# A change to a kernel

A Trainium2 kernel in Tile. Each change is traced through the code before it is run; then its result is given, and at the end why.

## The inputs

From the reference program:

~~~python
kernel_name = 'mk_audio_tower_d1_tok_aud1d512_400009'
~~~

The reference program's inputs, by name, type and shape:

~~~text
x: float32 [32, 160000]
L0_attn_W_Q: float32 [8, 512, 64]
L0_attn_W_K: float32 [8, 512, 64]
L0_attn_W_V: float32 [8, 512, 64]
L0_attn_W_G: float32 [512, 512]
L0_attn_W_O: float32 [512, 512]
L0_attn_gn_weight: float32 [512]
L0_attn_gn_bias: float32 [512]
L0_ffn_W: float32 [256, 512]
L0_ffn_B_param: float32 [256, 512]
L0_ffn_attn_cos: float32 [256, 512]
L0_ffn_attn_sin: float32 [256, 512]
L0_ffn_proj_cos_w: float32 [512, 256]
L0_ffn_proj_sin_w: float32 [512, 256]
~~~

## The kernel

This version passes the check below.

~~~python
import heapq
import math
from contextlib import ExitStack
import numpy as np
import concourse.bass as bass
import concourse.tile as tile
from concourse import mybir
from concourse._compat import with_exitstack
from concourse.masks import make_identity
F32 = mybir.dt.float32
I32 = mybir.dt.int32
I16 = mybir.dt.int16
AF = mybir.ActivationFunctionType
ALU = mybir.AluOpType
AX = mybir.AxisListType
PSUM = bass.MemoryType.PSUM
DRAM = bass.MemoryType.DRAM
P = 128
HOP = 512
H, DH = 8, 64
NF = 256
LUT = 4096
NC4 = HOP // P
EPS = 1e-5
SHARE = dict(rows=5.0, copy=2.5, norm=11.0, turn=0.7, rotary=4.2, scores=6.4, exps=1.5, head=3.5,
             pair=0.8, gate=3.5, silu=0.8, group=7.0, affine=5.0)
TIMES = dict(rows=3, copy=5, norm=2, turn=4, rotary=4, scores=4, exps=1, head=8, pair=4, gate=1,
             silu=1, group=1, affine=1)
WHOLE = sum(SHARE[k] * TIMES[k] for k in SHARE)
RING = 8
UNITS = 32
SLOT = 24
HALF = SLOT // 2
STARTS = (0, 2, 4, *range(6, 35))
AFF = -999.8
SLACK, PATIENT, QUICK = 800.0, 18000, (2, 32)
FROM, TO, LEAD, NARROW = -900.0, -899.0, 8.0, 2
NT = 3
TWO_PI32 = float(np.float32(2.0 * np.pi))
ANG = TWO_PI32 / LUT
PI32 = TWO_PI32 / 2.0
TO_IDX = float(np.float32(LUT / (2.0 * np.pi)))
RSQRT_SEED = 0x5F3759DF
DMA_NS = 500.0
class Plan:
    WAIT = 300.0
    LAND = 2500.0
    OWN = 0.8
    def __init__(self):
        self.ops = []
        self.other = {}
        self.wait = []
        self.slack = self.WAIT
    def add(self, key, eng, dur, fn, r=(), w=(), other=None):
        if other:
            self.other[len(self.ops)] = other
        self.wait.append(self.slack)
        self.ops.append((key, eng, dur, fn, tuple(r), tuple(w)))
    def named(self, name):
        return {x for o in self.ops for x in (*o[4], *o[5]) if x[0] == name}
    def lend(self, t, e, at, free, ready, coming):
        if ready["ACT"] or free["ACT"] > t or (coming["ACT"] and coming["ACT"][0][0] <= t):
            return None
        while coming["DVE"] and coming["DVE"][0][0] <= t:
            _, i = heapq.heappop(coming["DVE"])
            heapq.heappush(ready["DVE"], (self.ops[i][0], i))
        held = sorted(ready["DVE"])[int(free["DVE"] <= t):]
        for o in sorted((o for o in held if o[1] in self.other),
                        key=lambda o: (self.other[o[1]][0] > self.ops[o[1]][2], o)):
            if True:
                start = max(free["ACT"], at[o[1]])
                if coming["ACT"] and coming["ACT"][0][0] < start + self.OWN * self.other[o[1]][0]:
                    continue
                ready["DVE"].remove(o)
                heapq.heapify(ready["DVE"])
                return o[1], start
        return None
    def emit(self):
        ops = self.ops
        after = [[] for _ in ops]
        count = [0] * len(ops)
        writer, readers = {}, {}
        for i, (_, _, _, _, r, w) in enumerate(ops):
            before = set()
            for x in r:
                if x in writer:
                    before.add(writer[x])
            for x in w:
                if x in writer:
                    before.add(writer[x])
                before.update(readers.get(x, ()))
            before.discard(i)
            for b in before:
                after[b].append(i)
            count[i] = len(before)
            for x in r:
                readers.setdefault(x, []).append(i)
            for x in w:
                writer[x] = i
                readers[x] = []
        at = [0.0] * len(ops)
        free, ready, coming = {}, {}, {}
        for _, eng, _, _, _, _ in ops:
            free.setdefault(eng, 0.0)
            ready.setdefault(eng, [])
            coming.setdefault(eng, [])
        for i, n in enumerate(count):
            if n == 0:
                heapq.heappush(coming[ops[i][1]], (0.0, i))
        left = len(ops)
        while left:
            best = None
            for e in free:
                if ready[e]:
                    t = free[e]
                elif coming[e]:
                    t = max(free[e], coming[e][0][0])
                else:
                    continue
                if best is None or t < best[0]:
                    best = (t, e)
            t, e = best
            lent = self.lend(t, e, at, free, ready, coming)
            if lent:
                i, t = lent
                e = "ACT"
                dur, fn = self.other[i]
            else:
                while coming[e] and coming[e][0][0] <= t:
                    _, i = heapq.heappop(coming[e])
                    heapq.heappush(ready[e], (ops[i][0], i))
                _, i = heapq.heappop(ready[e])
                _, _, dur, fn, _, _ = ops[i]
            fn()
            free[e] = t + dur
            end = t + dur + (self.LAND if e == "SP" else 0.0)
            left -= 1
            for j in after[i]:
                same = ops[j][1] == e and e != "SP"
                at[j] = max(at[j], end + (0.0 if same else self.wait[i]))
                count[j] -= 1
                if count[j] == 0:
                    heapq.heappush(coming[ops[j][1]], (at[j], j))
        return max(free.values())
@with_exitstack
def tile_audio_tower(ctx: ExitStack, tc: tile.TileContext, t: dict, out: bass.AP):
    nc = tc.nc
    n_seq, S = t["frames"].shape[0], t["frames"].shape[3]
    STEP = (S - 1) // NT
    N = S - STEP * (NT - 1)
    assert STEP + 1 == N <= P
    ROW0 = [i * STEP for i in range(NT)]
    N_X, N_IX, N_TRIG, N_HOT, N_PA = 2, 5, 5, 4, 4
    const = ctx.enter_context(tc.tile_pool(name="const", bufs=1))
    psum = ctx.enter_context(tc.tile_pool(name="psum", bufs=1, space=PSUM))
    dram = ctx.enter_context(tc.tile_pool(name="dram", bufs=1, space=DRAM))
    ident = const.tile([P, P], F32, name="ident")
    make_identity(nc, ident)
    xT_d = dram.tile([P, NC4, n_seq * S], F32, name="xT_d")
    sums_d = dram.tile([NF // UNITS, 2, n_seq, UNITS, S], F32, name="sums_d")
    f_d = dram.tile([NF // UNITS, P, 2, NC4, UNITS], F32, name="f_d")
    wv_d = dram.tile([NC4, P, HOP], F32, name="wv_d")
    h_d = dram.tile([n_seq, S, HOP], F32, name="h_d")
    class Buffers:
        def __init__(self, name, pool, psum, n_rows=2):
            self.name = name
            self.n_ring = 0
            self.n_rows = n_rows
            self.rows_of = [(name, "h", g) for g in range(H // 2)]
            self.probs = [(name, "prob", a) for a in range(H)]
            def sb(key, *shape):
                return pool.tile([P, *shape], F32, name=f"{name}_{key}")
            self.ring = [sb(f"ring{i}", HOP) for i in range(n_rows)]
            self.u = sb("u", NC4, S)
            self.dec = [
                self.u[:, 2 * i : 2 * i + 2, :].rearrange("p c s -> p (c s)")[
                    :, : STEP * (NT - 1) + S] for i in range(2)]
            self.qk = [self.u[:, 2 * i : 2 * i + 2, :] for i in range(2)]
            self.h = sb("h", NT, HOP)
            flat = self.h.rearrange("p i d -> p (i d)")
            self.v = flat.rearrange("p (g j d) -> p j g d", g=NC4, j=NT)
            self.yT = flat.rearrange("p (g s) -> p g s", g=NC4)[:, :, :S]
            self.xnT = sb("xnT", NC4, S)
            self.prob = sb("prob", H, NT, S)
            wide = self.prob.rearrange("p a b s -> p (a b s)")
            self.wide = wide
            self.table, self.turn = (
                wide[:, a * NT * S : a * NT * S + 4 * S].rearrange("p (i s) -> p i s", s=S)
                for a in (H - 4, H - 2))
            self.raw = wide[:, H * NT * S - 2 * S :].rearrange("p (i s) -> p i s", s=S)
            self.room = self.probs[:3]
            self.hres = wide[:, : NT * HOP].rearrange("p (i d) -> p i d", d=HOP)
            self.sqT = wide[:, : NC4 * S].rearrange("p (c s) -> p c s", s=S)
            k = NC4 * S
            self.rT = wide[:H, k : k + S]
            self.of_head = wide[:, k + S : k + S + NC4 * H].rearrange("p (c h) -> p c h", h=H)
            k += S + NC4 * H
            self.head_w = wide[:H, k : k + NC4 * P].rearrange("p (c d) -> p c d", d=P)
            self.mx = [sb(f"mx{i}", 2) for i in range(2)]
            for key in ("sm", "gv", "gr", "gu"):
                setattr(self, key, sb(key, NT, H))
            self.st = sb("st", NT, nc.vector.BN_STATS_DIM)
            self.mv = sb("mv", NT, 2)
            for key in ("lv", "lr", "lu"):
                setattr(self, key, sb(key, NT))
            self.W = psum.tile([P, 4, 512], F32, name=f"{name}_W")
            self.sets = [self]
        def k(self, key, *i):
            return (self.name, key, *i)
        def banks(self, *i):
            return [self.k("W", x) for x in i]
        def every(self, key, n):
            return [self.k(key, x) for x in range(n)]
        def load(self, plan, key, src, r=()):
            i = self.n_ring % self.n_rows
            self.n_ring += 1
            plan.add(key, "SP", DMA_NS, lambda: nc.sync.dma_start(self.ring[i], src), r,
                     (self.k("ring", i),))
            return i
    def copy(plan, key, eng, n, dst, src, r, w):
        if eng == "ACT":
            plan.add(key, eng, 220 + 0.833 * n, lambda: nc.scalar.copy(dst, src), r, w)
        else:
            plan.add(key, eng, 160 + 1.042 * n, lambda: nc.vector.tensor_copy(dst, src), r, w,
                     (220 + 0.833 * n, lambda: nc.scalar.copy(dst, src)))
    def rsqrt(plan, key, val, r, u, kv, kr, ku, early):
        def seed():
            nc.vector.tensor_scalar(
                u.bitcast(I32), val.bitcast(I32), 1, None, ALU.logical_shift_right
            )
            nc.vector.tensor_scalar(
                r.bitcast(I32), u.bitcast(I32), -1.0, float(RSQRT_SEED), ALU.mult, ALU.add
            )
        def newton():
            for _ in range(3):
                nc.vector.scalar_tensor_tensor(u, r, -0.5, r, ALU.mult, ALU.mult)
                nc.vector.tensor_tensor(u, u, val, ALU.mult)
                nc.vector.scalar_tensor_tensor(r, u, 1.5, r, ALU.add, ALU.mult)
        def patient():
            for _ in range(3):
                nc.gpsimd.tensor_tensor(u, r, r, ALU.mult)
                nc.gpsimd.tensor_tensor(u, u, val, ALU.mult)
                nc.gpsimd.tensor_scalar(u, u, -0.5, 1.5, ALU.mult, ALU.add)
                nc.gpsimd.tensor_tensor(r, r, u, ALU.mult)
        plan.add(key, "DVE", 400, seed, (kv,), (kr, ku))
        if early:
            plan.add(key, "DVE", 1600, newton, (kv,), (kr, ku))
        else:
            plan.add(key, "POOL", PATIENT, patient, (kv,), (kr, ku))
    def layernorm(plan, key, x, early):
        for i in range(NT):
            def stats(i=i):
                nc.vector.bn_stats(x.st[:N, i, :], x.h[:N, i, :])
                nc.vector.bn_aggr(x.mv[:N, i, :], x.st[:N, i, :])
            plan.add(key, "DVE", 850, stats, x.rows_of, (x.k("mv", i),))
        plan.add(
            key, "DVE", 200,
            lambda: nc.vector.tensor_scalar(x.lv[:N], x.mv[:N, :, 1], 1.0, EPS, ALU.mult, ALU.add),
            x.every("mv", NT), (x.k("lv"),),
        )
        rsqrt(plan, key, x.lv[:N], x.lr[:N], x.lu[:N], x.k("lv"), x.k("lr"), x.k("lu"),
              early)
        for i in range(NT):
            plan.add(
                key, "DVE", 490,
                lambda i=i: nc.vector.tensor_scalar(
                    x.h[:N, i, :], x.h[:N, i, :], x.mv[:N, i, 0:1], x.lr[:N, i : i + 1],
                    ALU.subtract, ALU.mult,
                ),
                (x.k("mv", i), x.k("lr")), x.rows_of,
            )
    def transposed(plan, key, x):
        for c in range(NC4):
            def go(c=c):
                for i in range(NT):
                    nc.tensor.transpose(
                        x.W[:, c, ROW0[i] : ROW0[i] + N], x.h[:N, i, c * P : (c + 1) * P],
                        ident[:N, :N],
                    )
            plan.add(key, "PE", 400, go, x.rows_of, x.banks(c))
    def rows(plan, key, x, lhsT, src, r, order=range(NT), src_r=(), banks=(0, 1, 2)):
        for c in range(NC4):
            k = x.load(plan, key, src[c], src_r)
            for to, i in zip(banks, order):
                plan.add(
                    key, "PE", 970,
                    lambda c=c, i=i, k=k, to=to: nc.tensor.matmul(
                        x.W[:N, to, :], lhsT[:, c, ROW0[i] : ROW0[i] + N], x.ring[k],
                        start=(c == 0), stop=(c == NC4 - 1)
                    ),
                    (*r, x.k("ring", k)), x.banks(to),
                )
    def columns(plan, key, x, bank, src, y=None):
        y = y or x
        k = x.load(plan, key, src)
        w = x.ring[k].rearrange("p (c n) -> p c n", n=P)
        for c in range(NC4):
            plan.add(
                key, "PE", 600,
                lambda c=c: nc.tensor.matmul(y.W[:, bank, :S], w[:, c, :], x.xnT[:, c, :],
                                             start=(c == 0), stop=(c == NC4 - 1)),
                (x.k("xnT"), x.k("ring", k)), y.banks(bank),
            )
    def attention(plan, keys, sq, x, eng, swap_m=None, early=False, quick=False):
        done = [0.0]
        plan.slack = plan.WAIT if early else SLACK
        def step(stage=None):
            if stage:
                done[0] += SHARE[stage]
            return keys(done[0] / WHOLE)
        def residual(key, load):
            for i in range(NT):
                f0 = 1 if i and not load else 0
                d, s = h_d[sq, ROW0[i] + f0 : ROW0[i] + N, :], x.h[f0:N, i, :]
                if load:
                    plan.add(key, "SP", DMA_NS, lambda d=d, s=s: nc.sync.dma_start(s, d),
                             (("h_d", sq),), x.rows_of)
                else:
                    plan.add(key, "SP", DMA_NS, lambda d=d, s=s: nc.sync.dma_start(d, s),
                             x.rows_of, (("h_d", sq),))
        hs, probs, room, us = x.rows_of, x.probs, x.room, x.every("u", 2)
        W3 = x.W[:N, :NT, :]
        plan.add(step(), "SP", DMA_NS, lambda: nc.sync.dma_start(x.u, t["frames"][sq]), (), us)
        rows(plan, step("rows"), x, x.u, t["dct"], us)
        copy(plan, step("copy"), eng, NT * HOP, x.h[:N], W3, x.banks(0, 1, 2), hs)
        residual(step(), False)
        layernorm(plan, step("norm"), x, early or quick)
        transposed(plan, step("turn"), x)
        copy(plan, step("copy"), eng, NC4 * S, x.xnT, x.W[:, :, :S], x.banks(0, 1, 2, 3), (x.k("xnT"),))
        rows(plan, step("rows"), x, x.xnT, wv_d, (x.k("xnT"),), range(NT - 1, -1, -1),
             ("wv_d",))
        copy(plan, step("copy"), eng, NT * HOP, x.v[:N], W3.rearrange("n j (g d) -> n j g d", d=P),
             x.banks(0, 1, 2), hs)
        plan.add(step(), "POOL", 4000, lambda: nc.gpsimd.memset(x.v[0:1, : NT - 1], 0.0), (), hs)
        plan.add(step(), "SP", DMA_NS, lambda: nc.sync.dma_start(x.table, t["turn_qk"]),
                 (), probs[-4:-2])
        def rotary(g):
            key = step("rotary")
            y = x.sets[g % len(x.sets)]
            qk, kq = x.qk[g % 2], x.k("u", g % 2)
            columns(plan, key, x, 0, t["wq"][g], y)
            columns(plan, key, x, 1, t["wk"][g], y)
            if swap_m is None:
                columns(plan, key, x, 2, t["wq_s"][g], y)
                columns(plan, key, x, 3, t["wk_s"][g], y)
            else:
                copy(plan, key, eng, 2 * S, x.raw, y.W[:, 0:2, :S], y.banks(0, 1), probs[-1:])
                for i in range(2):
                    plan.add(key, "PE", 600,
                             lambda i=i: nc.tensor.matmul(y.W[:, 2 + i, :S], swap_m, x.raw[:, i, :],
                                                          start=True, stop=True),
                             probs[-1:], y.banks(2 + i))
            plan.add(key, "DVE", 1500,
                     lambda: nc.vector.tensor_tensor(x.turn, y.W[:, :, :S], x.table, ALU.mult),
                     (*probs[-4:-2], *y.banks(0, 1, 2, 3)), probs[-2:])
            plan.add(key, "DVE", 870,
                     lambda: nc.vector.tensor_tensor(
                         qk, x.turn[:, 0:2], x.turn[:, 2:4], ALU.add),
                     probs[-2:], (kq,))
        def scores(g):
            key = step("scores")
            qk, kq = x.qk[g % 2], x.k("u", g % 2)
            for i in range(NT):
                z = (g * NT + i) % (2 * len(x.sets))
                b, y = z % 2 * 2, x.sets[z // 2]
                m, km = x.mx[(g * NT + i) % 2], x.k("mx", (g * NT + i) % 2)
                def go(i=i, b=b, y=y):
                    for a in range(2):
                        nc.tensor.matmul(
                            y.W[:N, b + a, :S], qk[a * DH : a * DH + DH, 0, ROW0[i] : ROW0[i] + N],
                            qk[a * DH : a * DH + DH, 1, :], start=True, stop=True)
                plan.add(key, "PE", 690, go, (kq,), y.banks(b, b + 1))
                plan.add(key, "DVE", 800,
                         lambda b=b, m=m, y=y: nc.vector.tensor_reduce(
                             m[:N], y.W[:N, b : b + 2, :S], AX.X, ALU.max),
                         y.banks(b, b + 1), (km,))
                plan.add(key, "DVE", 810,
                         lambda i=i, b=b, m=m, y=y: nc.vector.tensor_tensor(
                             x.prob[:N, 2 * g : 2 * g + 2, i, :], y.W[:N, b : b + 2, :S],
                             m[:N].unsqueeze(2).to_broadcast((N, 2, S)), ALU.subtract),
                         (km, *y.banks(b, b + 1)), probs[2 * g : 2 * g + 2])
        for half in range(2):
            for g in (2 * half, 2 * half + 1):
                rotary(g)
            for g in (2 * half, 2 * half + 1):
                scores(g)
        key = step("exps")
        for a0 in (0, H // 2):
            def exps(a0=a0):
                if eng == "DVE":
                    nc.scalar.activation(x.prob[:N, a0 : a0 + H // 2], x.prob[:N, a0 : a0 + H // 2],
                                         AF.Exp)
                for a in range(a0, a0 + H // 2):
                    for i in range(NT if eng == "ACT" else 0):
                        nc.scalar.activation(x.prob[:N, a, i, :], x.prob[:N, a, i, :], AF.Exp,
                                             accum_out=x.sm[:N, i, a : a + 1])
                if a0:
                    nc.scalar.activation(x.lu[:1, 0:1], x.lu[:1, 0:1], AF.Silu)
            plan.add(-1e9 if a0 else key, "ACT", 1400 + (7700 if eng == "ACT" else 3350), exps,
                     probs[a0 : a0 + H // 2] if early else probs if not a0 else (),
                     [*probs[a0 : a0 + H // 2], x.k("sm", a0), x.k("lu")])
        if eng == "DVE":
            for a in range(0, H, 2):
                plan.add(step(), "DVE", 2080,
                         lambda a=a: nc.vector.tensor_reduce(
                             x.sm[:N, :, a : a + 2].rearrange("p i h -> p h i"),
                             x.prob[:N, a : a + 2], AX.X, ALU.add),
                         probs[a : a + 2], (x.k("sm", a // 4 * 4),))
        for hd in range(H):
            key = step("head")
            a, d = hd, hd % 2
            y, y3 = x.sets[-1 - hd % len(x.sets)], x.sets[hd // 2 % len(x.sets)]
            plan.add(key, "SP", DMA_NS,
                     lambda hd=hd, d=d: nc.sync.dma_start(x.dec[d], t["decay"][hd]),
                     (), (us[d],))
            for jj in range(NT):
                j = NT - 1 - jj
                def go(a=a, jj=jj, j=j, y=y):
                    for i in range(NT):
                        nc.tensor.transpose(
                            y.W[:N, jj, ROW0[i] : ROW0[i] + N],
                            x.prob[:N, a, i, ROW0[j] : ROW0[j] + N], ident[:N, :N],
                        )
                plan.add(key, "PE", 400, go, (probs[a],), y.banks(jj))
            def decayed(a=a, d=d, y=y):
                window = x.dec[d][:N].rearrange("p (a s) -> p a s", a=1)
                w3 = bass.AP(
                    tensor=window.tensor, offset=window.offset,
                    ap=[list(window.ap[0]), [STEP, NT], [1, S]],
                )
                nc.vector.tensor_tensor(x.prob[:N, a], y.W[:N, :NT, :S], w3, ALU.mult)
            plan.add(key, "DVE", 1150, decayed, (us[d], *y.banks(0, 1, 2)),
                     (probs[a],))
            if hd % 2 == 0:
                continue
            for jj in range(NT):
                def go(g=hd // 2, jj=jj, y3=y3):
                    for b in range(2):
                        nc.tensor.matmul(
                            y3.W[b * DH : (b + 1) * DH, 3, :S],
                            x.v[:N, jj, g, b * DH : (b + 1) * DH],
                            x.prob[:N, 2 * g + b, jj, :], start=(jj == 0), stop=(jj == NT - 1))
                plan.add(key, "PE", 650, go, (*probs[hd - 1 : hd + 1], hs[hd // 2]), y3.banks(3))
            plan.add(step("pair"), "DVE", 550,
                     lambda g=hd // 2, y3=y3: nc.vector.tensor_copy(x.yT[:, g, :], y3.W[:, 3, :S]),
                     y3.banks(3), (hs[hd // 2],),
                     (450, lambda g=hd // 2, y3=y3: nc.scalar.copy(x.yT[:, g, :], y3.W[:, 3, :S])))
        key = step("gate")
        y = x.sets[-1]
        for g in range(NC4):
            columns(plan, key, x, g, t["wg"][g], y)
        plan.add(step("silu"), "ACT", 1270,
                 lambda y=y: nc.scalar.activation(x.u, y.W[:, :, :S], AF.Silu),
                 y.banks(0, 1, 2, 3), us)
        key = step("group")
        def tables():
            nc.sync.dma_start(x.of_head, t["of_head"])
            nc.sync.dma_start(x.head_w, t["head_w"])
        plan.add(key, "SP", 2 * DMA_NS, tables, (), (room[2],))
        if eng == "ACT":
            plan.add(key, "ACT", 1300,
                     lambda: nc.scalar.activation(x.sqT, x.yT, AF.Square), hs, room[:2])
        else:
            plan.add(key, "DVE", 1460,
                     lambda: nc.vector.tensor_tensor(x.sqT, x.yT, x.yT, ALU.mult), hs, room[:2],
                     (1240, lambda: nc.scalar.activation(x.sqT, x.yT, AF.Square)))
        for i in range(NT):
            def sums(i=i):
                for c in range(NC4):
                    nc.tensor.matmul(x.W[:N, 0, i * H : (i + 1) * H],
                                     x.sqT[:, c, ROW0[i] : ROW0[i] + N], x.of_head[:, c, :],
                                     start=(c == 0), stop=(c == NC4 - 1))
            plan.add(key, "PE", 820, sums, room, x.banks(0))
        def variance():
            f = lambda tl: tl[:N].rearrange("p i h -> p (i h)")
            nc.vector.scalar_tensor_tensor(f(x.gv), f(x.sm), EPS, f(x.sm), ALU.mult, ALU.mult)
            nc.vector.scalar_tensor_tensor(
                f(x.gv), x.W[:N, 0, : NT * H], 1.0 / DH, f(x.gv), ALU.mult, ALU.add)
        plan.add(key, "DVE", 480, variance, (x.k("sm", 0), x.k("sm", 4), *x.banks(0)), (x.k("gv"),))
        rsqrt(plan, key, x.gv[:N], x.gr[:N], x.gu[:N], x.k("gv"), x.k("gr"), x.k("gu"),
              early or quick)
        def factors():
            for i in range(NT):
                nc.tensor.transpose(x.W[:H, 1, ROW0[i] : ROW0[i] + N], x.gr[:N, i, :], ident[:N, :N])
        plan.add(step("turn"), "PE", 400, factors, (x.k("gr"),), x.banks(1))
        plan.add(step(), "DVE", 500,
                 lambda: nc.vector.tensor_copy(x.rT, x.W[:H, 1, :S]), x.banks(1), (room[1],))
        key = step("turn")
        for c in range(NC4):
            plan.add(key, "PE", 610,
                     lambda c=c: nc.tensor.matmul(x.W[:, c, :S], x.head_w[:, c, :], x.rT,
                                                  start=True, stop=True),
                     room[1:], x.banks(c))
        key = step("affine")
        plan.add(key, "DVE", 1460,
                 lambda: nc.vector.tensor_tensor(x.sqT, x.yT, x.W[:, :, :S], ALU.mult),
                 (*hs, *x.banks(0, 1, 2, 3)), room[:2])
        residual(step(), True)
        for c in range(NC4):
            plan.add(key, "DVE", 530,
                     lambda c=c: nc.vector.scalar_tensor_tensor(
                         x.u[:, c, :], x.sqT[:, c, :], gnb[:, c : c + 1], x.u[:, c, :],
                         ALU.add, ALU.mult),
                     room[:2], us)
        rows(plan, step("rows"), x, x.u, t["wo"], us)
        plan.add(step("copy"), "DVE", 1760,
                 lambda: nc.vector.tensor_tensor(x.h[:N], x.h[:N], W3, ALU.add),
                 x.banks(0, 1, 2), hs)
        residual(step(), False)
        layernorm(plan, step("norm"), x, early or quick)
        transposed(plan, step("turn"), x)
        key = step("copy")
        copy(plan, key, eng, NC4 * S, x.u, x.W[:, :, :S], x.banks(0, 1, 2, 3), us)
        plan.add(key, "SP", DMA_NS,
                 lambda: nc.sync.dma_start(xT_d[:, :, sq * S : (sq + 1) * S], x.u),
                 us, (("xT_d", sq),))
    def output(plan, key, sq, x, second=False):
        plan.slack = SLACK
        room, hs, sums, us = x.room, x.rows_of, x.u, x.every("u", 2)
        hres, h, order = x.hres, x.h, (0, 1, 2)
        if second:
            wide = x.wide[:, 3 * NT * S : 3 * NT * S + 2 * NT * HOP]
            hres, h = (wide[:, i * NT * HOP : (i + 1) * NT * HOP].rearrange("p (i d) -> p i d", d=HOP)
                       for i in range(2))
            sums, us, room, hs, order = x.xnT, [x.k("xnT")], x.probs[3:5], x.probs[4:7], (3, 0, 1)
        plan.add(key, "SP", 1, lambda: None, (), us)
        for b in range(NF // UNITS):
            m, r0 = b * UNITS // P, b * UNITS % P
            plan.add(key, "SP", DMA_NS,
                     lambda m=m, r0=r0, b=b: nc.sync.dma_start(
                         sums[r0 : r0 + UNITS, 2 * m : 2 * m + 2, :],
                         sums_d[b, :, sq].rearrange("k n s -> n k s")),
                     (("sums_d", sq, b), *us), (x.k("sums", sq, b),))
        for i in range(NT):
            plan.add(
                key, "SP", DMA_NS,
                lambda i=i: nc.sync.dma_start(
                    hres[:N, i, :], h_d[sq, ROW0[i] : ROW0[i] + N, :]),
                (("h_d", sq),), room,
            )
        rows(plan, key, x, sums, t["proj"],
             (*us, *(x.k("sums", sq, b) for b in range(NF // UNITS))), banks=order)
        for j, n in ((0, 3),) if not second else ((0, 1), (1, 2)):
            plan.add(key, "ACT", 220 + 427 * n,
                     lambda j=j, n=n: nc.scalar.activation(
                         h[:N, j : j + n], x.W[:N, order[j] : order[j] + n, :], AF.Silu),
                     x.banks(*order[j : j + n]), hs)
        plan.add(key, "DVE", 1760,
                 lambda: nc.vector.tensor_tensor(h[:N], h[:N], hres[:N], ALU.add),
                 room, hs)
        for i in range(NT):
            f0 = 1 if i else 0
            plan.add(
                key, "SP", DMA_NS,
                lambda i=i, f0=f0: nc.sync.dma_start(
                    out[sq, ROW0[i] + f0 : ROW0[i] + N, :], h[f0:N, i, :]),
                hs, (("out", sq, i),),
            )
    pools = {}
    now = {}
    used = {}
    def new(name, i, shape, dt=F32, bufs=1, pool="work"):
        now[name, i] = pools[pool].tile(shape, dt, tag=name, name=name, bufs=bufs)
        return now[name, i]
    def place(name, bufs):
        used[name] = used.get(name, -1) + 1
        return used[name] % bufs
    def every(i):
        return [("ix", i, z) for z in range(SLOT)]
    def ffn_round(plan, k0, blk, ring):
        plan.slack = plan.WAIT
        r, sq0 = len(ring), ring[0]
        n_banks = -(-r // 4)
        inside = [min(4, r - 4 * bk) for bk in range(n_banks)]
        spread = {1: 4, 2: 2, 3: 1, 4: 1}
        full = SLOT if r > 1 else 4 * N_HOT
        slots, room = [[]], full
        for c in range(NC4):
            for n in range(UNITS):
                b0 = 0
                while b0 < r:
                    if not room:
                        slots.append([])
                        room = full
                    nb = min(room, r - b0)
                    slots[-1].append((n, c, b0, nb, full - room))
                    b0 += nb
                    room -= nb
        banks, hot, xs, fs = {}, {}, {}, {}
        key = k0
        for parts in slots:
            first, last = parts is slots[0], parts is slots[-1]
            L = sum(o[3] for o in parts)
            E = L * S
            for c in dict.fromkeys(o[1] for o in parts):
                if c not in xs:
                    y, fz = xs[c], fs[c] = place("xT", N_X), place("f", N_X)
                    plan.add(key - 10, "SP", DMA_NS,
                             lambda c=c, fz=fz: nc.sync.dma_start(
                                 new("f", fz, [P, 2, UNITS], bufs=N_X), f_d[blk, :, :, c, :]),
                             ("f_d",), (("f", fz),))
                    plan.add(key - 10, "SP", DMA_NS,
                             lambda c=c, y=y: nc.sync.dma_start(
                                 new("xT", y, [P, RING * S], bufs=N_X)[:, : r * S],
                                 xT_d[:, c, sq0 * S : (sq0 + r) * S]),
                             [("xT_d", sq) for sq in ring], (("xT", y),))
            for n, c in dict.fromkeys((o[0] // 4 * 4, o[1]) for o in parts):
                if (n, c) not in hot:
                    z = hot[n, c] = place("hot", N_HOT)
                    plan.add(key - 4, "SP", DMA_NS,
                             lambda n=n, c=c, z=z: nc.sync.dma_start(
                                 new("hot", z, [P, 4, 2, 32], bufs=N_HOT),
                                 t["hot"][:, c, blk * UNITS + n : blk * UNITS + n + 4]),
                             (), (("hot", z),))
            x = [place("ix", N_IX) for _ in range(2)]
            for n, c, b0, nb, at in parts:
                def index(x=x, n=n, b0=b0, nb=nb, at=at, y=xs[c], fz=fs[c]):
                    f = now["f", fz]
                    nc.vector.tensor_scalar(
                        ix[:, x[0], at * S : (at + nb) * S],
                        now["xT", y][:, b0 * S : (b0 + nb) * S],
                        f[:, 0, n : n + 1], f[:, 1, n : n + 1], ALU.mult, ALU.add)
                def index_act(x=x, n=n, b0=b0, nb=nb, at=at, y=xs[c], fz=fs[c]):
                    f = now["f", fz]
                    nc.scalar.activation(
                        ix[:, x[0], at * S : (at + nb) * S],
                        now["xT", y][:, b0 * S : (b0 + nb) * S], AF.Identity,
                        bias=f[:, 1, n : n + 1], scale=f[:, 0, n : n + 1])
                plan.add(key, "DVE", 276 + 0.521 * nb * S, index,
                         (("f", fs[c]), ("xT", xs[c])), (("ix", x[0], at),),
                         (376 + 0.834 * nb * S, index_act))
            def quarter(x=x, E=E):
                nc.vector.tensor_scalar(
                    ix[:, x[1], :E], ix[:, x[0], :E], float(LUT // 4), None, ALU.add)
            plan.add(key, "DVE", 170 + 0.26 * E, quarter, every(x[0]), every(x[1]))
            def mask(x=x, E=E):
                for i in ([slice(x[0], x[1] + 1)] if x[0] < x[1] else [slice(i, i + 1) for i in x]):
                    nc.vector.tensor_scalar(ix[:, i, :E], ix[:, i, :E], LUT - 1, LUT // 2,
                                            ALU.bitwise_and, ALU.bitwise_xor)
            plan.add(key, "DVE", 170 + 0.26 * 2 * E, mask, (), [*every(x[0]), *every(x[1])])
            for k in (1, 0):
                w = sorted(place("trig", N_TRIG) for _ in range(2))
                run = L // len(w)
                assert run * len(w) == L
                def sines(k=k, x=x, w=w, run=run, L=L):
                    if len(w) > 1:
                        o = trig[:, w[0] : w[1] + 1 : w[1] - w[0], : run * S]
                        i = ix[:, x[1 - k], : L * S].rearrange("p (h e) -> p h e", h=2)
                    else:
                        o, i = trig[:, w[0], : L * S], ix[:, x[1 - k], : L * S]
                    nc.scalar.activation(o, i, AF.Sin, bias=-PI32, scale=ANG)
                plan.add(key, "ACT", 115 + 0.8333 * E, sines, every(x[1 - k]),
                         [("trig", h) for h in w])
                if first:
                    banks[k] = [place("pa", N_PA) for _ in range(n_banks)]
                for h, z in enumerate(w):
                    mine = [(n, c, b, at + b - b0 - h * run) for n, c, b0, nb, at in parts
                            for b in range(b0, b0 + nb) if 0 <= at + b - b0 - h * run < run]
                    def go(k=k, z=z, mine=mine, first=first and h == 0):
                        if first:
                            for p in banks[k]:
                                new("pa", p, [P, 512], bufs=N_PA, pool="bank")
                        step = 4 if 1 in inside else 2
                        for some in dict.fromkeys((n // step, c) for n, c, *_ in mine):
                            for bk, p in enumerate(banks[k]):
                                q = inside[bk]
                                wide = spread[q]
                                for n, c, b, at in mine:
                                    if (n // step, c) != some or b // 4 != bk:
                                        continue
                                    g = b - 4 * bk + q * (n % wide)
                                    nc.tensor.matmul(
                                        now["pa", p][g * 32 : g * 32 + 32, :S],
                                        now["hot", hot[n // 4 * 4, c]][:, n % 4, k, :],
                                        trig[:, z, at * S : (at + 1) * S],
                                        start=(n < wide and c == 0),
                                        stop=(n >= UNITS - wide and c == NC4 - 1),
                                    )
                    plan.add(key - 1, "PE", 156 * run, go,
                             (("trig", z), *(("hot", hot[o[0] // 4 * 4, o[1]]) for o in mine)),
                             [("pa", p) for p in banks[k]])
                key += L / SLOT
                if not last:
                    continue
                for bk, p in enumerate(banks[k]):
                    q, sq = inside[bk], sq0 + 4 * bk
                    plan.add(key, "DVE", 490,
                             lambda p=p, rows=32 * q * spread[q]: nc.vector.tensor_copy(
                                 new("part", 0, [P, S])[:rows], now["pa", p][:rows, :S]),
                             (("pa", p),), ("part",),
                             (450, lambda p=p, rows=32 * q * spread[q]: nc.scalar.copy(
                                 new("part", 0, [P, S])[:rows], now["pa", p][:rows, :S])))
                    def store(k=k, q=q, sq=sq):
                        part, wide = now["part", 0], spread[q]
                        if wide == 1:
                            nc.sync.dma_start(
                                sums_d[blk, k, sq : sq + q].rearrange("q n s -> (q n) s"),
                                part[: q * 32])
                            return
                        for g in range(4):
                            b, u = g % q, g // q
                            nc.sync.dma_start(sums_d[blk, k, sq + b, u::wide],
                                              part[g * 32 + u : g * 32 + 32 : wide, :])
                    plan.add(key, "SP", DMA_NS * (4 if spread[q] > 1 else 1), store, ("part",),
                             [("sums_d", sq + b, blk) for b in range(q)])
    def load(key, *shape):
        tl = const.tile([P, *shape], F32, name=key)
        nc.sync.dma_start(tl, t[key])
        return tl
    gnb = load("gnb", NC4)
    def affine(plan, key, x):
        both = x.wide[:, : 2 * NC4 * NF]
        whole = x.wide[:, 2 * NC4 * NF : 3 * NC4 * NF].bitcast(I32)
        fs, fb = both[:, : NC4 * NF], both[:, NC4 * NF :]
        wf = x.xnT.rearrange("p c s -> p (c s)")[:, : NC4 * NF]
        probs = x.probs[:4]
        def fetch():
            for tl, key in ((fs, "fw"), (fb, "fb")):
                nc.sync.dma_start(tl.rearrange("p (c n) -> p c n", n=NF), t[key])
        plan.add(key, "SP", 2 * DMA_NS, fetch, (), probs)
        plan.add(key, "ACT", 1100, lambda: nc.scalar.activation(fs, fs, AF.Abs), (), probs)
        def go():
            nc.vector.tensor_scalar(fs, fs, 1.0, None, ALU.add)
            nc.vector.reciprocal(fs, fs)
            nc.vector.tensor_scalar(fs, fs, TO_IDX, None, ALU.mult)
            nc.vector.tensor_scalar(fb, fb, TO_IDX, None, ALU.mult)
            nc.vector.tensor_copy(whole, fb)
            nc.vector.tensor_copy(wf, whole)
            nc.vector.tensor_tensor(fb, fb, wf, ALU.subtract)
            nc.vector.tensor_scalar(whole, whole, LUT - 1, None, ALU.bitwise_and)
            nc.vector.tensor_copy(wf, whole)
            nc.vector.tensor_tensor(fb, fb, wf, ALU.add)
        plan.add(key, "DVE", 14000, go, (), [x.k("xnT"), *probs])
        def store():
            b4 = both.rearrange("p (k c n) -> p k c n", k=2, n=NF)
            for blk in range(NF // UNITS):
                nc.sync.dma_start(f_d[blk], b4[:, :, :, blk * UNITS : (blk + 1) * UNITS])
        plan.add(key, "SP", NF // UNITS * DMA_NS, store, probs, ("f_d",))
    def centre(plan, key, x):
        wide = x.wide
        w = wide[:, : NC4 * HOP].rearrange("p (c d) -> p c d", d=HOP)
        w3 = wide[:, : NC4 * HOP].rearrange("p (n e) -> p n e", e=DH)
        m = wide[:, NC4 * HOP : NC4 * HOP + NC4 * H]
        probs = x.room
        def fetch():
            for c in range(NC4):
                nc.sync.dma_start(w[:, c, :], t["wv"][c])
        plan.add(key, "SP", NC4 * DMA_NS, fetch, (), probs)
        def go():
            nc.vector.tensor_reduce(m, w3, AX.X, ALU.add)
            nc.vector.tensor_scalar(m, m, 1.0 / DH, None, ALU.mult)
            nc.vector.tensor_tensor(
                w3, w3, m.unsqueeze(2).to_broadcast((P, NC4 * H, DH)), ALU.subtract)
        plan.add(key, "DVE", 5000, go, (), probs)
        def store():
            for c in range(NC4):
                nc.sync.dma_start(wv_d[c], w[:, c, :])
        plan.add(key, "SP", NC4 * DMA_NS, store, probs, ("wv_d",))
    plan = Plan()
    inner = ExitStack()
    A = Buffers("a", const, psum)
    first = inner.enter_context(tc.tile_pool(name="early", bufs=1))
    swap_m = first.tile([P, P], F32, name="swap_m")
    for i in range(2):
        nc.vector.tensor_copy(swap_m[:, i::2], ident[:, 1 - i :: 2])
    B = Buffers("b", first,
                inner.enter_context(tc.tile_pool(name="early_psum", bufs=1, space=PSUM)), 4)
    B.sets = [B, A]
    centre(plan, -999.93, B)
    affine(plan, AFF, A)
    attention(plan, lambda x: -1000.0 + x, 0, B, "ACT", swap_m, True)
    ix = trig = None
    def swap():
        nonlocal ix, trig
        inner.close()
        pools["work"] = ctx.enter_context(tc.tile_pool(name="work", bufs=1))
        pools["bank"] = ctx.enter_context(tc.tile_pool(name="bank", bufs=1, space=PSUM))
        ix = pools["work"].tile([P, N_IX, SLOT * S], I16, name="ix")
        trig = pools["work"].tile([P, N_TRIG, HALF * S], F32, name="trig")
    plan.add(-99.0, "SP", 1, swap, (), [
        *plan.named("b"), *((z, y) for z in ("xT", "f") for y in range(N_X)), "part",
        *(("hot", z) for z in range(N_HOT)), *(("trig", z) for z in range(N_TRIG)), *(z for i in range(N_IX) for z in every(i))])
    attention(plan, lambda x: FROM + (TO - FROM) * x, 1, A, "ACT", None, True)
    life = NF // UNITS
    n_rounds = STARTS[-1] + life
    rings, key_of = [], [0.0]
    for rd in range(n_rounds):
        rings.append([q for q, st in enumerate(STARTS) if st <= rd < st + life])
        key_of.append(key_of[-1] + 2.0 * UNITS * NC4 * len(rings[-1]) / SLOT)
    times, p, k = [], 2, max(TO, 0.0)
    while p < n_seq:
        due = [(key_of[STARTS[q]] - LEAD - k) / (q - p + 1) for q in range(p, n_seq)]
        for _ in range(int(np.argmin(due)) + 1):
            times.append(k)
            k += min(due)
            p += 1
    times.append(k)
    events = []
    for rd in range(n_rounds):
        events.append((key_of[rd], 3, lambda rd=rd: ffn_round(plan, key_of[rd], rd % life, rings[rd])))
    shift = [0.0] * len(times)
    for q, st in enumerate(STARTS):
        b = int(q > 0 and STARTS[q - 1] == st)
        k = key_of[st + life] + 3 + b
        after = [i for i, y in enumerate(times[:-1]) if y >= k]
        if after:
            k = times[after[0]] + shift[after[0]]
            shift[after[0]] += 7.5
        events.append((k, 0, lambda k=k, q=q, second=b == 1 and not after: output(
            plan, k, q, A, second)))
    for i in range(len(times) - 1):
        k, e = times[i] + shift[i], times[i + 1]
        narrow = len(rings[int(np.searchsorted(key_of, k, "right")) - 1]) <= NARROW
        events.append((k, 1, lambda k=k, e=e, i=i, narrow=narrow: attention(
            plan, lambda x: k + (e - k) * x, 2 + i, A, "ACT" if narrow else "DVE",
            quick=QUICK[0] <= i + 2 < QUICK[1])))
    for _, _, go in sorted(events, key=lambda y: y[:2]):
        go()
    with tc.manual_schedule():
        plan.emit()
def _constants(S):
    f = np.float32
    k = np.arange(HOP)[:, None].astype(np.float64)
    tt = np.arange(HOP)[None, :].astype(np.float64)
    d = np.cos(np.pi * (2.0 * tt + 1.0) * k / (2.0 * HOP))
    scale = np.full((HOP, 1), np.sqrt(2.0 / HOP))
    scale[0, 0] = np.sqrt(1.0 / HOP)
    dct = (scale * d).astype(f)
    c = {"dct": _rows(dct.T)}
    half = DH // 2
    sv = ((np.arange(0, DH, 2, dtype=f) + f(0.4 * DH)) / f(1.4 * DH)).astype(f)
    power = (np.arange(S, dtype=f) / f(512)).astype(f)
    zeta = np.power(sv[None, :].astype(np.float64), power[:, None]).astype(f)
    freq = (np.arange(half, dtype=f) / f(half)).astype(np.float64)
    inv_freq = (f(1.0) / np.power(10000.0, freq).astype(f)).astype(f)
    ang = (np.arange(S, dtype=f)[:, None] * inv_freq[None, :]).astype(np.float64)
    sin, cos = np.sin(ang).astype(f), np.cos(ang).astype(f)
    both = []
    for val in (cos, sin):
        for z in (zeta, (f(1.0) / zeta).astype(f)):
            both.append(np.tile(np.repeat(val * z, 2, axis=-1).T, (2, 1)))
    for b in both[2:]:
        b[0::2] *= f(-1.0)
    c["turn_qk"] = np.ascontiguousarray(np.stack(both, 1))
    lo, hi = f(math.log(1.0 / 32)), f(math.log(1.0 / 512))
    step = np.arange(H, dtype=f) / f(H - 1)
    lin = (lo * (f(1.0) - step) + hi * step).astype(f)
    lin[-1] = hi
    gam = (f(1.0) - np.exp(lin.astype(np.float64)).astype(f)).astype(f)
    off = (S - 1) // NT * (NT - 1)
    dist = np.abs(np.arange(P)[:, None] + off - np.arange(off + S)[None, :])
    dec = np.power(gam.astype(np.float64)[:, None, None], dist[None].astype(np.float64))
    c["decay"] = dec.astype(f)
    d = np.arange(HOP)
    c["of_head"] = np.zeros((P, NC4, H), f)
    c["of_head"][d % P, d // P, d // DH] = 1.0
    return c
def _features(w):
    return np.ascontiguousarray(w.reshape(-1, P, w.shape[-1]).transpose(1, 0, 2))
def _rows(w):
    return np.ascontiguousarray(w.reshape(-1, P, w.shape[-1]))
def _columns(w):
    return np.ascontiguousarray(
        w.reshape(NC4, P, NC4, P).transpose(2, 1, 0, 3)
    ).reshape(NC4, P, HOP)
def _layout(x, W_Q, W_K, W_V, W_G, W_O, gn_weight, gn_bias, W, B_param, attn_cos, attn_sin, pc, psn):
    nb, length = x.shape
    pad = HOP - length % HOP
    S = (length + pad) // HOP
    fr = np.pad(x, ((0, 0), (0, pad))).reshape(nb, S, NC4, P)
    a = {"frames": np.ascontiguousarray(fr.transpose(0, 3, 2, 1))}
    def heads(w):
        return w.transpose(1, 0, 2).reshape(HOP, H * DH)
    a["wq"], a["wk"], a["wg"] = _columns(heads(W_Q)), _columns(heads(W_K)), _columns(W_G)
    a["wq_s"], a["wk_s"] = (
        _columns(heads(w).reshape(HOP, -1, 2)[:, :, ::-1].reshape(HOP, -1)) for w in (W_Q, W_K))
    a["wv"], a["wo"] = _rows(heads(W_V)), _rows(W_O)
    a["head_w"] = np.zeros((H, NC4, P), np.float32)
    d = np.arange(HOP)
    a["head_w"][d // DH, d // P, d % P] = gn_weight
    a["gnb"] = np.ascontiguousarray(gn_bias.reshape(NC4, P).T)
    a["fw"], a["fb"] = _features(W.T), _features(B_param.T)
    n = np.arange(NF)
    att = np.stack([_features(attn_cos.T), _features(attn_sin.T)], 2)
    hot = np.zeros((P, NC4, NF, 2, 32), np.float32)
    hot[:, :, n, :, n % 32] = att.transpose(3, 0, 1, 2)
    a["hot"] = hot
    pr = np.stack([pc.T.reshape(-1, P, HOP), psn.T.reshape(-1, P, HOP)], 1)
    a["proj"] = np.ascontiguousarray(pr.reshape(-1, P, HOP))
    a.update(_constants(S))
    return a, S
_ARGS = [
    "x", "L0_attn_W_Q", "L0_attn_W_K", "L0_attn_W_V", "L0_attn_W_G", "L0_attn_W_O",
    "L0_attn_gn_weight", "L0_attn_gn_bias", "L0_ffn_W", "L0_ffn_B_param",
    "L0_ffn_attn_cos", "L0_ffn_attn_sin", "L0_ffn_proj_cos_w", "L0_ffn_proj_sin_w",
]
def kernel(**inputs):
    import concourse.bacc as bacc
    from concourse.bass_utils import run_bass_kernel_spmd
    arrays, S = _layout(*(np.asarray(inputs[k]) for k in _ARGS))
    nb = np.asarray(inputs["x"]).shape[0]
    nc = bacc.Bacc("TRN2", target_bir_lowering=False, num_devices=1,
                   dynamic_dma_scratch_size=1024)
    aps = {
        k: nc.dram_tensor(f"in_{k}", a.shape, mybir.dt.from_np(a.dtype), kind="ExternalInput").ap()
        for k, a in arrays.items()
    }
    out = nc.dram_tensor("out", (nb, S, HOP), F32, kind="ExternalOutput").ap()
    with tile.TileContext(nc) as tc:
        tile_audio_tower(tc, aps, out)
    r = run_bass_kernel_spmd(nc, [{f"in_{k}": a for k, a in arrays.items()}], core_ids=[0])
    return r.results[0]["out"]
~~~

## The check

Each version is built for the chip and then run in the instruction-level simulator with its race detector on. The run must end, and the outputs must be finite and agree with the reference within bounds. A version can fail by a data race, a semaphore race, a deadlock, NaN or inf, wrong values, a read of memory that it has not written, or a refusal by the build. The simulator fills memory that was never written with NaN and refuses most reads of bytes that still belong to an earlier tile. Tile gives a tile its slot at its first write; tiles of one tag take their slots in the order in which the code first writes them, while other ready work may be reordered; a deadlock over slots is found when the kernel is built.

## Change 1, to the kernel above

~~~diff
--- before.py
+++ after.py
@@ -556,6 +556,63 @@
                     out[sq, ROW0[i] + f0 : ROW0[i] + N, :], h[f0:N, i, :]),
                 hs, (("out", sq, i),),
             )
+    def closing(plan, key, sq, x):
+        plan.slack = SLACK
+        us, last = x.every("u", 2), NF // UNITS - 1
+        rows_of = [P, P, P - UNITS, P - UNITS]
+        ends = x.wide[:, NT * HOP : (NT + 2) * HOP].rearrange("p (k d) -> p k d", d=HOP)
+        def fetch():
+            for g in range(P // UNITS):
+                for k in range(2):
+                    nc.sync.dma_start(ends[g * UNITS : (g + 1) * UNITS, k, :],
+                                      t["proj"][2 + k][P - UNITS :])
+        ours = x.k("closing")
+        plan.add(key, "SP", 1, lambda: None, (), (*us, *x.room, *x.rows_of, ours))
+        plan.add(key, "SP", 2 * P // UNITS * DMA_NS, fetch, (ours,), (x.k("ends"),))
+        for b in range(last):
+            m, r0 = b * UNITS // P, b * UNITS % P
+            plan.add(key, "SP", DMA_NS,
+                     lambda m=m, r0=r0, b=b: nc.sync.dma_start(
+                         x.u[r0 : r0 + UNITS, 2 * m : 2 * m + 2, :],
+                         sums_d[b, :, sq].rearrange("k n s -> n k s")),
+                     (("sums_d", sq, b), ours), (x.k("sums", sq, b),))
+        for i in range(NT):
+            plan.add(
+                key, "SP", DMA_NS,
+                lambda i=i: nc.sync.dma_start(
+                    x.hres[:N, i, :], h_d[sq, ROW0[i] : ROW0[i] + N, :]),
+                (("h_d", sq), ours), (x.k("res", i),))
+        for c in range(NC4):
+            j = x.load(plan, key, t["proj"][c])
+            some = range(4) if c < 2 else range(4, last)
+            for i in range(NT):
+                plan.add(
+                    key, "PE", 1050,
+                    lambda c=c, i=i, j=j: nc.tensor.matmul(
+                        x.W[:N, i, :], x.u[: rows_of[c], c, ROW0[i] : ROW0[i] + N],
+                        x.ring[j][: rows_of[c]], start=(c == 0), stop=False),
+                    (ours, *(x.k("sums", sq, b) for b in some), x.k("ring", j)), x.banks(i))
+        for k in (1, 0):
+            for i in range(NT):
+                plan.add(
+                    key, "PE", 1050,
+                    lambda k=k, i=i: nc.tensor.matmul(
+                        x.W[:N, i, :], x.xnT[:, k, ROW0[i] : ROW0[i] + N], ends[:, k, :],
+                        start=False, stop=(k == 0)),
+                    (x.k("ends"), ("last", k)), x.banks(i))
+        for i in range(NT):
+            f0 = 1 if i else 0
+            plan.add(key, "ACT", 650,
+                     lambda i=i: nc.scalar.activation(x.h[:N, i], x.W[:N, i, :], AF.Silu),
+                     (ours, *x.banks(i)), (x.k("end", i),))
+            plan.add(key, "DVE", 650,
+                     lambda i=i: nc.vector.tensor_tensor(
+                         x.h[:N, i], x.h[:N, i], x.hres[:N, i], ALU.add),
+                     (x.k("res", i),), (x.k("end", i),))
+            plan.add(key, "SP", DMA_NS,
+                     lambda i=i, f0=f0: nc.sync.dma_start(
+                         out[sq, ROW0[i] + f0 : ROW0[i] + N, :], x.h[f0:N, i, :]),
+                     (x.k("end", i),), (("out", sq, i),))
     pools = {}
     now = {}
     used = {}
@@ -567,23 +624,25 @@
         return used[name] % bufs
     def every(i):
         return [("ix", i, z) for z in range(SLOT)]
-    def ffn_round(plan, k0, blk, ring):
+    def ffn_round(plan, k0, blk, ring, final):
         plan.slack = plan.WAIT
         r, sq0 = len(ring), ring[0]
         n_banks = -(-r // 4)
         inside = [min(4, r - 4 * bk) for bk in range(n_banks)]
         spread = {1: 4, 2: 2, 3: 1, 4: 1}
         full = SLOT if r > 1 else 4 * N_HOT
-        slots, room = [[]], full
+        sizes = [4, 4, 8, *[full] * 7] if final else [full]
+        slots, room = [[]], sizes[-1]
         for c in range(NC4):
             for n in range(UNITS):
                 b0 = 0
                 while b0 < r:
                     if not room:
                         slots.append([])
-                        room = full
+                        sizes = sizes[: max(1, len(sizes) - 1)]
+                        room = sizes[-1]
                     nb = min(room, r - b0)
-                    slots[-1].append((n, c, b0, nb, full - room))
+                    slots[-1].append((n, c, b0, nb, sizes[-1] - room))
                     b0 += nb
                     room -= nb
         banks, hot, xs, fs = {}, {}, {}, {}
@@ -684,6 +743,12 @@
                     continue
                 for bk, p in enumerate(banks[k]):
                     q, sq = inside[bk], sq0 + 4 * bk
+                    if final:
+                        plan.add(key, "DVE", 490,
+                                 lambda k=k, p=p: nc.vector.tensor_copy(A.xnT[:, k, :], now["pa", p][:, :S]),
+                                 (("pa", p), *(() if k else (A.k("xnT"),))),
+                                 (("last", k), *((A.k("xnT"),) if k else ())))
+                        continue
                     plan.add(key, "DVE", 490,
                              lambda p=p, rows=32 * q * spread[q]: nc.vector.tensor_copy(
                                  new("part", 0, [P, S])[:rows], now["pa", p][:rows, :S]),
@@ -797,9 +862,15 @@
     times.append(k)
     events = []
     for rd in range(n_rounds):
-        events.append((key_of[rd], 3, lambda rd=rd: ffn_round(plan, key_of[rd], rd % life, rings[rd])))
+        events.append((key_of[rd], 3, lambda rd=rd: ffn_round(
+        plan, key_of[rd], rd % life, rings[rd], rd == n_rounds - 1)))
     shift = [0.0] * len(times)
+    assert len(rings[-1]) == 1
     for q, st in enumerate(STARTS):
+        if q == n_seq - 1:
+            events.append((key_of[st + life - 1] + 4, 0, lambda k=key_of[st + life - 1] + 4: closing(
+                plan, k, n_seq - 1, A)))
+            continue
         b = int(q > 0 and STARTS[q - 1] == st)
         k = key_of[st + life] + 3 + b
         after = [i for i, y in enumerate(times[:-1]) if y >= k]
~~~

### Trace

1. The diff, in order.
- New `closing(plan, key, sq, x)`: touches `x.u`, `x.h`, `x.hres`, a new view `ends` of `x.wide`, `x.ring`, banks 0 to 2 of `x.W`, and `x.xnT`. It reads `sums_d` for `b in range(7)`, `h_d` and `t["proj"]`, and writes `out`.
- `ffn_round` gains `final`. With it, slot sizes become `[4, 4, 8, *[full] * 7]`, taken from the end.
- At the end of each `k` in the final round, the PSUM bank is copied to `A.xnT[:, k, :]`. `continue` skips the `part` copy and the store into `sums_d`.
- The events pass `rd == n_rounds - 1`, and sequence `n_seq - 1` gets `closing` at `key_of[st + life - 1] + 4` in place of `output`.

2. Slot sizes. `STARTS` has 3 + 29 = 32 entries, the last being 34. `life` = 256 // 32 = 8 and `n_rounds` = 42, so the final round is 41. A sequence is in it when st > 33, so only st = 34 is in the ring and the assertion holds. With r = 1, `full` = 4 * 4 = 16 and `sizes` = [4, 4, 8, 16 x 7], which sums to 128 = `NC4` * `UNITS`. The first slot has room 16. At each refill the list loses its last entry: seven slots of 16, then 8, 4, 4. The offset `sizes[-1] - room` runs from 0 to 15 in the first slot, 0 to 7 in the eighth, and 0 to 3 in the last. `run` = L // 2 is 8, 4, 2, so `assert run * len(w) == L` holds. Hot tiles per slot are 4, 2, 1, 1 within `N_HOT` = 4. This closes.

3. Does the final bank hold a usable stationary operand? `spread[1]` = 4, so g = n % 4 and the four 32-row groups fill all 128 partitions. Each group holds a partial sum over its own n, with zeros in the other one-hot rows. `start` is set for n < 4 at c == 0, once per group, and groups lie in different 32-partition quadrants. The Trainium skill's PSUM page makes the zero region bank x written quadrants, so no group clears another. `ends` repeats the same 32 projection rows four times, so a K = 128 matmul sums the groups correctly, provided the block matches those rows.

4. `ends` and its space. It covers columns 1536 to 2559 of `x.wide`; `hres` ends at 1536, so they do not overlap. The fence names `x.room`, three probs or 9*S columns. Whether 9*S reaches 2560 depends on S. Even beyond `room`, the tile itself has 24*S columns, and Tile tracks the actual accesses. Partition starts 0, 32, 64, 96 are plain DMA destinations. The matmul slices `[: rows_of[c]]` use 128 or 96 partitions from 0, with both operands matching. No illegal operand appears.

5. Ordering of `closing` against earlier work. Its event key is `key_of[41] + 4`; round 41 is traced at `key_of[41]`, and `output` of sequence 30 (st 33, 33 + 8 = 41) at `key_of[41] + 3`. Thus `closing` is added last. The no-op writes `us`, `room`, `rows_of` and `ours`, so it follows all readers of those buffers; every later user of them carries `ours` or a key derived from it. The end matmuls read `("last", k)`, written by the copies in round 41. `A.xnT` is not used by `output`, since `STARTS` has no equal neighbours and `second` stays false. The `k` = 1 copy takes `A.k("xnT")` as a write, after the last attention's readers. The orders close.

6. Which block does the final round compute? `closing` sets `last = NF // UNITS - 1` = 7. It loads `sums_d[b]` for b = 0..6 and pairs the on-chip result with `t["proj"][2 + k][P - UNITS :]`, the rows of features 224 to 255, which is block 7. The event, however, calls
`ffn_round(plan, key_of[rd], rd % life, rings[rd], rd == n_rounds - 1)`.
For rd = 41 that is 41 % 8 = 1. Is sequence 31's block order really rotated? By hand for rd 34 to 41: blk = 2, 3, 4, 5, 6, 7, 0, 1. The first trip is block 2, a middle trip (rd 38) is block 6, and the last is block 1. Block 7 for this sequence is produced in round 39 and stored to `sums_d[7]`.

7. Who writes `sums_d[1, :, 31]`? The only writer of `sums_d` is `store`, with `sums_d[blk, k, sq + b, u::wide]`. For blk = 1, rounds are rd = 1, 9, 17, 25, 33, 41. Sequence 31 is live only in rounds 34 to 41, so only rd = 41 could write it. There `if final:` ends in `continue` before `store` is defined or added. Round 33 has ring members up to st = 33, which is sequence 30, so it does not cover it either. No write exists.

8. Who reads it? In `closing`, b = 1 gives m = 0, r0 = 32:
`x.u[r0 : r0 + UNITS, 2 * m : 2 * m + 2, :]` from `sums_d[b, :, sq].rearrange("k n s -> n k s")`.
This reads `sums_d[1, :, 31]`. The plan key `("sums_d", 31, 1)` has no writer, so `emit` gives no dependency and issues the load after `ours`. Nothing stops it, and no later line replaces the bytes before `x.u[: rows_of[c], c, ...]` feeds the c = 0 and c = 1 matmuls with 128 rows, rows 32 to 63 among them. The memory was never written, which the simulator holds as NaN.

9. The same mismatch has a second effect. Block 1's on-chip sums are multiplied by block 7's projection rows, and the stored `sums_d[7, :, 31]` is never loaded. With any finite filler the last sequence would still be wrong.

10. Remaining places. The final activation reads banks 0 to 2 after `stop`; the accumulation opens at c = 0 and continues through the `ends` matmuls in the same bank, with one open group per bank. `out` rows for i = 0..2 match those of `output`. Nothing here fails earlier.

11. Forecast. The fault certain on every schedule is the load of `sums_d[1, :, 31]`, which no instruction writes because the final round is block 1 rather than 7. It is met before its NaN can travel through the matmul to `out`, and before the wrong projection pairing could be compared. The likeliest report is a read of unwritten memory; the same bytes appearing as NaN is the next possibility.

Verdict before the run: it reads memory that it has not written, or goes out of bounds (chance of passing: 3 in 100).

### Result

The version produced NaN or inf.

~~~text
NonfiniteError: sums_d_69 has 20032 nan elements, 100%
~~~

## Trying a fix

Steps 6 to 8 found it: the message's `sums_d` operand, all NaN, is the load of block 1. Its 20032 elements are 2 * `UNITS` * S, so S = 313. The repair here finishes on block 7; rotating all rounds keeps `closing` and `t["proj"]` consistent.

~~~diff
--- before.py
+++ after.py
@@ -864,5 +864,5 @@
     for rd in range(n_rounds):
         events.append((key_of[rd], 3, lambda rd=rd: ffn_round(
-        plan, key_of[rd], rd % life, rings[rd], rd == n_rounds - 1)))
+        plan, key_of[rd], (rd - n_rounds) % life, rings[rd], rd == n_rounds - 1)))
     shift = [0.0] * len(times)
     assert len(rings[-1]) == 1
~~~

Round 41 now computes (41 - 42) % 8 = 7, and rounds 34 to 40 store blocks 0 to 6, exactly what `closing` loads. Any eight consecutive rounds still cover every block once, so `output` remains complete. With S = 313, `room` has 2817 columns and covers `ends`. Slot counts do not change. The remaining risk is a fault in the new accumulation or its ordering that the NaN hid, but the code shows none. Chance of passing: 88 in 100.

The patched version passed the check.

The run confirms that the NaN is gone and that the outputs agree with the reference; the patched version was not run on a chip. The patch cures the fault: all blocks but the one kept on chip are stored, and that one is block 7. It gives up nothing of the change, only shifting the order in which every sequence meets its blocks. `closing` could be mended instead, but new loads and new rows of `ends` would not be enough: with block 1 left out, rows 32 to 63 lie inside what the `c` = 0 and `c` = 1 matmuls read, and `rows_of` can only cut rows at the end.

## Why change 1 failed

The rule is that every block a consumer loads needs a writer, and that a block kept on chip must be the one the consumer leaves out. It comes from the code; the NaN fill comes from the check's terms. Before the change `store` ran in every round, so any rotation of the blocks was safe. By the code a chip is harmed too: it would feed leftover DRAM bytes to the matmuls and pair block 1's sums with block 7's rows (not run).

The trace in hindsight. Steps 6 to 8 decided it. One claim misses: step 11, "The likeliest report is a read of unwritten memory". The run reported a NonfiniteError, which the step held as next possibility. The message settles step 4's open S, so `room` covers `ends`. Step 9's second fault, the wrong projection rows and the unloaded block 7, is real in the code but the failing run did not report it; the patched version does not have it, because its final round is block 7.

To carry over. When a step of a rotating schedule is special-cased to skip its store, compute which block that step holds by its own formula (`rd % life`) and compare it with the block the consumer leaves out.
